# A change to a kernel

A Trainium2 kernel in raw Bass. Each change is traced through the code before it is run; then its result is given, and at the end why.

## The inputs

From the reference program:

~~~python
kernel_name = 'mk_metaformer_d1_conv_nchw128_r2_5d9802'
~~~

The reference program's inputs, by name, type and shape:

~~~text
x: float32 [4, 64, 32, 32]
L0_conv_wq: float32 [64, 64]
L0_conv_wk: float32 [64, 64]
L0_conv_wv: float32 [64, 64]
L0_conv_rel_x: float32 [4, 7]
L0_conv_rel_y: float32 [4, 7]
L0_ffn_ffn_w1: float32 [33, 19, 64, 256]
L0_ffn_ffn_b1: float32 [33, 19, 256]
L0_ffn_ffn_w2: float32 [33, 19, 256, 64]
L0_ffn_ffn_b2: float32 [33, 19, 64]
L0_ffn_wq: float32 [33, 19, 64, 64]
L0_ffn_wk: float32 [33, 19, 64, 64]
L0_ffn_wv: float32 [33, 19, 64, 64]
L0_ffn_wo: float32 [33, 19, 64, 64]
L0_ffn_attn_mask: bool [33, 19]
L0_ffn_ffn_mask: bool [33, 19]
~~~

## The kernel

This version passes the check below. Parts that the changes do not touch are left out, as marked.

~~~python
from contextlib import ExitStack
import concourse.bass as bass
from concourse import mybir
F32 = mybir.dt.float32
F32R = mybir.dt.float32r
I32 = mybir.dt.int32
U32 = mybir.dt.uint32
U8 = mybir.dt.uint8
ALU = mybir.AluOpType
ACT = mybir.ActivationFunctionType
X = mybir.AxisListType.X
P = 128
C = 64
HH, WW = 32, 32
NPOS = HH * WW
COLS = 2 * NPOS
KS, PAD = 7, 3
HP, WP = HH + 2 * PAD, WW + 2 * PAD
BR, BC = 8, 16
KR, KC = BR + KS - 1, BC + KS - 1
NKEY = KR * KC
NCH, CH = 3, 103
NPAIR = 16
TX, TY = BC - 1 + 32, BR - 1 + 32
NBLK = NPOS // (BR * BC)
NB, NOPS, HID = 33, 19, 256
NTILE = 16
NT = 2 * NTILE
NKC = NPOS // P
SCALE = float(C) ** -0.5
LN_C_EPS, LN_T_EPS = 1e-6, 1e-5
GBANK = (2, 6, 6, 6)
QBANK, VBANK, BBANK = (0, 1, 7, 7), (4, 5, 7, 7), (2, 3, 6, 7)
W2COLS = 2 * C + 2 + 1
TWICE = ((0, 0), (1, 0), (0, 1), (1, 1))
def build(nc, x, w_q, w_k, w_v, bias_tables, key_onehot, masks, ident, mean_mat, spread_mat, iotas,
          step_masks, attn_pack, ffn_w1, ffn_pack, out):
    with ExitStack() as ctx:
        def sb(name, shape, dt=F32):
            return ctx.enter_context(nc.sbuf_tensor(name, shape, dt))
        def sem(name):
            return ctx.enter_context(nc.semaphore(name))
        ps = ctx.enter_context(nc.psum_tensor("ps", [P, 8, 512], F32))
        eye = sb("eye", [P, P])
        mean_w = sb("mean_w", [P, P + 2 * 32])
        centre_w = sb("centre_w", [P, P])
        spread_w = sb("spread_w", [P, 2, P])
        idle_in = sb("idle_in", [P, 512])
        masks_xy = sb("masks_xy", [P, BR * BC])
        onehot = sb("onehot", [P, NKEY])
        wqk_bd = sb("wqk_bd", [P, P])
        wq_nat = sb("wq_nat", [C, C])
        wk_nat = sb("wk_nat", [C, C])
        wv_bd = sb("wv_bd", [P, P])
        rel_tab = sb("rel_tab", [C, TX + TY])
        tabs = sb("tabs", [P, 2, TX + TY])
        osum = sb("osum", [P, COLS])
        eps_c = sb("eps_c", [P, 2])
        ones_c = sb("ones_c", [P, 1])
        spare = sb("spare", [P, 1])
        x2 = sb("x2", [P, 2, HH, WW])
        xc = sb("xc", [P, COLS])
        sq = sb("sq", [P, COLS])
        h2 = sb("h2", [P, COLS])
        arena = sb("arena", [P, 2 * 2 * NKC * 512])
        n_v = 2 * HP * WP
        q_map = arena[:, 0:COLS].rearrange("p (a x r c) -> p a x r c", a=2, x=2, c=BC)
        q_blk = arena[:, 0:COLS].rearrange("p (a n q) -> p a n q", a=2, q=BR * BC)
        b_map = arena[:, COLS:2 * COLS].rearrange("p (a n r c) -> p a n r c", a=2, r=BR, c=BC)
# ... lines 70 to 79 left out
        masks8 = sb("masks8", [NOPS, 2, NB], U8)
# ... lines 81 to 84 left out
        table = sb("table", [1, NOPS * (NB + 1)], I32)
# ... lines 86 to 95 left out
        vk = late[:, 0:COLS].rearrange("p (b c d) -> p b c d", b=2, d=P)
        pr = late[:, COLS:2 * COLS].rearrange("p (n k) -> p n k", n=2)
        h_pad = late[:, 0:n_v].rearrange("p (a h w) -> p a h w", a=2, w=WP)
        h_in = h_pad[:, :, PAD:PAD + HH, PAD:PAD + WW]
        w1d = sb("w1d", [P, HID])
        w2p = sb("w2p", [P, W2COLS])
        hid = [arena[:, t * COLS:t * COLS + COLS].rearrange("p (a b) -> p a b", a=4) for t in range(2)]
        next_steps = nc.dram_tensor("next_steps", (NOPS, NB + 1), I32, kind="Internal").ap()
        names = """x0_loaded x1_loaded eye_loaded w_loaded c_loaded m_loaded t_loaded mean_loaded s_loaded zeroed w_zeroed eps_set
            idle_set centre_ready centred centre_copied squared var_ready std_ready normed tab_ready tab_copied q_ready q_copied
            v_ready v_copied bias_ready bias_added v_staged scores_ready
            negmax_ready exp_done rinv_ready probs_ready probs_turned pt_copied v_turned
            vk_copied pv_done mixed spread_ready row_turned dve_step op_max decided passed
            info_read ffn_done table_ready table_spilled table_loaded
            inv_ready aw_loaded fw_loaded fold_ready fold_a fold_d g_ready g_high g_low
            vo_ready vo_copied s_ready s_negmax s_exp s_rinv s_prob s_turned s_pt s_pv
            h_ready twice_set twice_ready twice_high twice_low key_high key_twin key_low key_low_twin
            hid_ready relu_act relu_dve hid_down summed stored""".split()
        S = {n: sem(n) for n in names}
# ... lines 115 to 126 left out
            def sections():
                return eng.snap(n_att, min_val=0, max_val=NB) + eng.snap(n_ffn, min_val=0, max_val=NB)
# ... lines 129 to 143 left out
                def section(mask, work, done):
                    with eng.If(eng.snap(mask, min_val=0, max_val=2) > 0):
                        work(eng.snap(n_att, min_val=0, max_val=NB),
                             eng.snap(n_ffn, min_val=0, max_val=NB),
                             eng.snap(event, min_val=0, max_val=NB),
                             eng.snap(eng.snap(step, min_val=0, max_val=NB - 1) * NOPS
                                      + eng.snap(op, min_val=0, max_val=NOPS - 1)))
                        eng.reg_add(done, done, 1)
# ... lines 152 to 155 left out
            def run(attention, feed_forward):
                eng.reg_mov(last, step)
                with eng.Fori(step, NB, stride):
                    run_event(attention, feed_forward)
                    eng.reg_alu(stride, step, last, op=ALU.subtract)
                    eng.reg_mov(last, step)
            return load_next, run, sections
        @block.sync
        def _(sp):
            sp.dma_start(mean_w[:], mean_mat).then_inc(S["mean_loaded"], 16)
            sp.dma_start(x2[0:C, 0], x_parts[0][0]).then_inc(S["x0_loaded"], 16)
            sp.dma_start(x2[0:C, 1], x_parts[1][0]).then_inc(S["x1_loaded"], 16)
            for r in range(2):
                for odd in range(2):
                    sp.dma_start(spread_w[C * r:C * r + C, odd, :],
                                 spread_mat[C * r:C * r + C, 2 * (2 * r + odd), :]).then_inc(S["s_loaded"], 16)
            sp.wait_ge(S["w_zeroed"], 1)
            for h in range(2):
                sp.dma_start(wv_bd[C * h:C * h + C, C * h:C * h + C], w_v).then_inc(S["w_loaded"], 16)
            sp.dma_start(masks_xy[:], masks).then_inc(S["c_loaded"], 16)
            sp.dma_start(onehot[:], key_onehot).then_inc(S["c_loaded"], 16)
            sp.wait_ge(S["table_ready"], 1)
            sp.dma_start(next_steps, ahead_i[:]).then_inc(S["table_spilled"], 16)
            sp.wait_ge(S["table_spilled"], 16)
            sp.dma_start(table[:], next_steps.rearrange("p n -> (p n)").unsqueeze(0)
                         ).then_inc(S["table_loaded"], 16)
            def attention(a, f, ev, row):
                sp.wait_ge(S["fold_d"], a + 1)
                sp.dma_start(wa[:], attn_pack[bass.ds(row, 1)].rearrange("o c k d -> (o c) k d")
                             ).then_inc(S["aw_loaded"], 16)
            def feed_forward(a, f, ev, row):
                sp.wait_ge(S["ffn_done"], f + 1)
                for h in range(2):
                    sp.dma_start(w1d[C * h:C * h + C, :],
                                 ffn_w1[bass.ds(row, 1)].rearrange("o c k -> (o c) k")
                                 ).then_inc(S["fw_loaded"], 16)
                sp.dma_start(w2p[:], ffn_pack[bass.ds(row, 1)].rearrange("o p k -> (o p) k")
                             ).then_inc(S["fw_loaded"], 16)
            load_next, run, sections = routing(sp)
# ... lines 195 to 197 left out
            for j in range(4):
                sp.wait_ge(S["summed"], base + j + 1)
                sp.sem_inc(S["passed"], 1)
                for h in range(2):
                    sp.dma_start(o_parts[j // 2][h][:, (j % 2) * 512:(j % 2) * 512 + 512],
                                 osum[C * h:C * h + C, j * 512:j * 512 + 512]).then_inc(S["stored"], 16)
            sp.wait_ge(S["stored"], 16 * 8)
        @block.gpsimd
        def _(pool):
            nc.gpsimd.memset(ones_c[:], 1.0)
            nc.gpsimd.memset(wv_bd[:], 0.0)
            nc.gpsimd.memset(tabs[:], 0.0)
            nc.gpsimd.memset(wqk_bd[:], 0.0).then_inc(S["w_zeroed"], 1)
            nc.gpsimd.memset(h_pad[:], 0.0)
            nc.gpsimd.memset(v_pad[:], 0.0)
            nc.gpsimd.memset(v_st[:], 0.0)
            nc.gpsimd.memset(prob[:], 0.0)
            nc.gpsimd.memset(qk_bd[:], 0.0)
            nc.gpsimd.memset(vo_bd[:], 0.0).then_inc(S["zeroed"], 1)
            for p in range(NPAIR):
                b2, hb, xb = p // 8, p % 8 // 2, p % 2
                pool.wait_ge(S["v_copied"], 2 * b2 + (1 if hb == 0 else 2))
                if p >= 2:
                    pool.wait_ge(S["v_turned"], p - 1)
                src = v_pad[:, b2:b2 + 1, BR * hb:BR * hb + KR, BC * xb:BC * xb + KC]
                nc.gpsimd.tensor_tensor(
                    v_st[:, xb, 0:NKEY].rearrange("p (a r c) -> p a r c", a=1, c=KC), src,
                    ones_c[:].unsqueeze(2).unsqueeze(3).broadcast_to([P, 1, KR, KC]), ALU.mult
                    ).then_inc(S["v_staged"], 1)
            def add_up(j):
                s = slice(j * 512, j * 512 + 512)
                nc.gpsimd.tensor_tensor(osum[:, s], x2f[:, s], h2[:, s], ALU.add
                                        ).then_inc(S["summed"], 1)
            pool.wait_ge(S["h_ready"], 4)
            for j in range(4):
                add_up(j)
        @block.tensor
        def _(pe):
            def centre(j):
                nc.tensor.matmul(ps[:, j, :], centre_w[:], x2f[:, j * 512:j * 512 + 512],
                                 start=True, stop=True).then_inc(S["centred"], 1)
            def variance(k, j):
                pe.wait_ge(S["squared"], 4 * k + j + 1)
                if j >= 2:
                    pe.wait_ge(S["h_ready" if k else "normed"], j - 1)
                for s in range(4):
                    mm = nc.tensor.matmul(ps[32 * s:32 * s + 32, 4 + 2 * (j % 2), 0:P], mean_w[:, P:P + 32],
                                          sq[:, j * 512 + P * s:j * 512 + P * s + P], start=True, stop=True)
                mm.then_inc(S["var_ready"], 1)
            def spread(k, j):
                pe.wait_ge(S["inv_ready"], 4 * k + j + 1)
                for odd in range(2):
                    for r in range(2):
                        mm = nc.tensor.matmul(ps[:, 4 + 2 * (j % 2) + r, P * odd:P * odd + P],
                                              spread_w[C * r:C * r + C, odd, :],
                                              sq[C * r:C * r + C, j * 512:j * 512 + P], start=True, stop=True)
                mm.then_inc(S["spread_ready"], 1)
            pe.wait_ge(S["idle_set"], 1)
            for i in range(3):
                nc.tensor.matmul(ps[:, 6, :], idle_in[:, 0:P], idle_in[:], start=True, stop=True)
            pe.wait_ge(S["t_loaded"], 48)
            for h in range(2):
                nc.tensor.matmul(ps[C * h:C * h + C, 7, 0:TX + TY], wq_nat[:], rel_tab[:],
                                 start=True, stop=True)
            for h in range(2):
                mm = nc.tensor.matmul(ps[C * h:C * h + C, 7, P:P + C], wq_nat[:], wk_nat[:],
                                      start=True, stop=True)
            mm.then_inc(S["tab_ready"], 1)
            for i in range(2):
                nc.tensor.matmul(ps[:, 6, :], idle_in[:, 0:P], idle_in[:], start=True, stop=True)
            def queries(j):
                pe.wait_ge(S["normed"], j + 1)
                r0 = 16 * (j % 2)
                nc.tensor.matmul(ps[:, QBANK[j], :], wqk_bd[:], h_in[:, j // 2, r0:r0 + 16, :],
                                 start=True, stop=True).then_inc(S["q_ready"], 1)
            def values(j):
                pe.wait_ge(S["normed"], 3)
                r0 = 16 * (j % 2)
                nc.tensor.matmul(ps[:, VBANK[j], :], wv_bd[:], h_in[:, j // 2, r0:r0 + 16, :],
                                 start=True, stop=True).then_inc(S["v_ready"], 1)
            def biases(a, half):
                pe.wait_ge(S["normed"], 2 + 2 * a)
                bank = BBANK[2 * a + half]
                by_row = ps[:, bank, :].rearrange("p (x n r c) -> p x n r c", x=2, n=4, r=BR)
                by_col = ps[:, bank, :].rearrange("p (x r c) -> p x r c", x=2, c=8)
                rows = h_in[:, a].rearrange("p (n r) (x c) -> p x n r c", r=BR, x=2)
                cols = h_in[:, a].rearrange("p r (x c) -> p x r c", x=2)
                for i in range(8):
                    c = 8 * half + i
                    for h in range(2):
                        nc.tensor.matmul(by_col[C * h:C * h + 32, :, :, i],
                                         tabs[:, h, BC - 1 - c:BC - 1 - c + 32], cols[:, :, :, c],
                                         start=True, stop=True)
                        mm = nc.tensor.matmul(by_row[C * h + 32:C * h + C, :, :, i, :],
                                              tabs[:, h, TX + BR - 1 - i:TX + BR - 1 - i + 32],
                                              rows[:, :, :, i, 8 * half:8 * half + 8],
                                              start=True, stop=True)
                mm.then_inc(S["bias_ready"], 1)
            pe.wait_ge(S["centre_ready"], 1)
            pe.wait_ge(S["x0_loaded"], 32)
            centre(0)
            centre(1)
            variance(0, 0)
            pe.wait_ge(S["x1_loaded"], 32)
# ... lines 302 to 305 left out
            centre(3)
            pe.wait_ge(S["tab_copied"], 4)
            spread(0, 1)
            variance(0, 2)
            pe.wait_ge(S["centre_copied"], 1)
            queries(0)
            variance(0, 3)
            pe.wait_ge(S["centre_copied"], 2)
            queries(1)
            spread(0, 2)
            pe.wait_ge(S["centre_copied"], 3)
            biases(0, 0)
            spread(0, 3)
            pe.wait_ge(S["centre_copied"], 4)
            biases(0, 1)
            def scores(p):
                a, hb, xb = p // 8, p % 8 // 2, p % 2
                blk = 4 * xb + hb
                if p >= 2:
                    pe.wait_ge(S["exp_done"], p - 1)
                for h in range(2):
                    nc.tensor.matmul(ps[:, 2 * xb + h, 0:NKEY], q_blk[C * h:C * h + C, a, blk, :],
                                     h_pad[C * h:C * h + C, a, BR * hb:BR * hb + KR, BC * xb:BC * xb + KC],
                                     start=True, stop=False)
                for h in range(2):
                    mm = nc.tensor.matmul(ps[:, 2 * xb + h, 0:NKEY], b_blk[C * h:C * h + C, a, blk, :],
                                          onehot[C * h:C * h + C, :], start=False, stop=True)
                mm.then_inc(S["scores_ready"], 1)
            def turn_values(p):
                pp = p % 2
                pe.wait_ge(S["v_staged"], p + 1)
                if p > 0:
                    pe.wait_ge(S["vk_copied"], p)
                for c in range(NCH):
                    mm = nc.tensor.transpose(ps[0:CH, 6, c * P:c * P + P],
                                             v_st[:, pp, c * CH:c * CH + CH], eye[:])
                mm.then_inc(S["v_turned"], 1)
            def turn_probs(p):
# ... lines 344 to 352 left out
            def mix(p):
# ... lines 354 to 358 left out
                for c in range(NCH):
                    for h in range(2):
                        mm = nc.tensor.matmul(ps[C * h:C * h + C, 7, 0:P],
                                              v_key[0:CH, pp, c, C * h:C * h + C],
                                              prob_t[0:CH, pp, h, c, :],
                                              start=(c == 0), stop=(c == NCH - 1))
                mm.then_inc(S["pv_done"], 1)
            pe.wait_ge(S["w_loaded"], 32)
            values(0)
            pe.wait_ge(S["c_loaded"], 32)
            pe.wait_ge(S["q_copied"], 2)
            pe.wait_ge(S["bias_added"], 2)
            scores(0)
            scores(1)
            values(1)
            biases(1, 0)
            pe.wait_ge(S["v_copied"], 2)
            turn_probs(0)
            biases(1, 1)
# ... lines 378 to 387 left out
            for p in range(2, NPAIR - 2):
# ... lines 389 to 395 left out
                if p == 6:
                    pe.wait_ge(S["q_copied"], 4)
                scores(p + 2)
                turn_values(p + 1)
                if p in (2, 3):
                    pe.wait_ge(S["q_copied"], p + 1)
                if p in (4, 5):
                    pe.wait_ge(S["v_copied"], p - 1)
                mix(p)
            def turn_row(bank, src=h2):
                nc.tensor.transpose(ps[0:1, bank, 0:P], src[:, 0:1], eye[:]).then_inc(S["row_turned"], 1)
            turn_probs(14)
            turn_row(1, x2f)
# ... lines 409 to 428 left out
            def attention(a, f, ev, row):
# ... lines 430 to 440 left out
                def twice(c, bank):
                    for h in range(2):
                        mm = nc.tensor.matmul(ps[:, bank + h, :], twice_w[C * h:C * h + C, :],
                                              h2[C * h:C * h + C, c * 512:c * 512 + 512],
                                              start=True, stop=True)
                    mm.then_inc(S["twice_ready"], 1)
                def queries(b2, c):
                    if b2 == 1:
                        pe.wait_ge(S["g_low"], 8 * a + 4 + 2 * c)
                    s0 = b2 * NPOS + c * 512
                    nc.tensor.matmul(ps[:, GBANK[2 * b2 + c], :], qk_bd[:], h2[:, s0:s0 + 512],
                                     start=True, stop=True).then_inc(S["g_ready"], 1)
                def values(b2, cs, bank):
                    for i, c in enumerate(cs):
                        s0 = b2 * NPOS + c * P
                        mm = nc.tensor.matmul(ps[:, bank + i // 4, (i % 4) * P:(i % 4) * P + P],
                                              h2[:, s0:s0 + P], vo_bd[:], start=True, stop=True)
                    mm.then_inc(S["vo_ready"], 1)
# ... lines 459 to 578 left out
        def _(act):
            def load_table(func):
                nc.scalar.activation(spare[:, 0:1], eps_c[:, 0:1], func)
            def square(k, j):
                act.wait_ge(S["centred"], 4 * k + j + 1)
                nc.scalar.activation(sq[:, j * 512:j * 512 + 512], ps[:, j, :],
                                     ACT.Square).then_inc(S["squared"], 1)
                nc.scalar.copy(xc[:, j * 512:j * 512 + 512], ps[:, j, :]).then_inc(S["centre_copied"], 1)
            def root(k, j):
                act.wait_ge(S["var_ready"], 4 * k + j + 1)
                nc.scalar.activation(sq[:, j * 512:j * 512 + P], ps[:, 4 + 2 * (j % 2), 0:P], ACT.Sqrt,
                                     bias=eps_c[:, k:k + 1]).then_inc(S["std_ready"], 1)
            act.dma_start(wq_nat[:], w_q).then_inc(S["t_loaded"], 16)
            act.dma_start(wk_nat[:], w_k).then_inc(S["t_loaded"], 16)
            act.dma_start(rel_tab[:], bias_tables).then_inc(S["t_loaded"], 16)
            act.dma_start(eye[:], ident).then_inc(S["eye_loaded"], 16)
            act.dma_start(x2[C:P, 0], x_parts[0][1]).then_inc(S["x0_loaded"], 16)
            act.dma_start(masks8[:], step_masks).then_inc(S["m_loaded"], 16)
            act.dma_start(iota[:], iotas).then_inc(S["m_loaded"], 16)
            act.dma_start(x2[C:P, 1], x_parts[1][1]).then_inc(S["x1_loaded"], 16)
            act.wait_ge(S["eps_set"], 1)
            load_table(ACT.Sqrt)
            act.wait_ge(S["w_zeroed"], 1)
            act.wait_ge(S["tab_ready"], 1)
            for h in range(2):
                nc.scalar.copy(tabs[C * h:C * h + C, h, :], ps[C * h:C * h + C, 7, 0:TX + TY]
                               ).then_inc(S["tab_copied"], 1)
                nc.scalar.copy(wqk_bd[C * h:C * h + C, C * h:C * h + C], ps[C * h:C * h + C, 7, P:P + C]
                               ).then_inc(S["tab_copied"], 1)
            square(0, 0)
            square(0, 1)
            root(0, 0)
            square(0, 2)
            root(0, 1)
            square(0, 3)
            root(0, 2)
            root(0, 3)
            load_table(ACT.Exp)
            def copy_queries(j):
                act.wait_ge(S["q_ready"], j + 1)
                r0 = 16 * (j % 2)
                nc.scalar.copy(q_map[:, j // 2, :, r0:r0 + 16, :].rearrange("p x r c -> p r x c"),
                               ps[:, QBANK[j], :].rearrange("p (r x c) -> p r x c", x=2, c=BC)
                               ).then_inc(S["q_copied"], 1)
            def copy_projected(j):
                act.wait_ge(S["v_ready"], j + 1)
                r0 = PAD + 16 * (j % 2)
                nc.scalar.copy(v_pad[:, j // 2, r0:r0 + 16, PAD:PAD + WW],
                               ps[:, VBANK[j], :].rearrange("p (r w) -> p r w", w=WW)
                               ).then_inc(S["v_copied"], 1)
            def exps(p):
# ... lines 630 to 633 left out
                for h in range(2):
                    ins = nc.scalar.activation(prob[:, pp, h, 0:NKEY], ps[:, 2 * pp + h, 0:NKEY],
                                               ACT.Exp, bias=negmax[:, pp, h:h + 1],
                                               accum_out=rowsum[:, pp, h:h + 1])
                ins.then_inc(S["exp_done"], 1)
            def copy_turned(p):
                pp = p % 2
                act.wait_ge(S["probs_turned"], p + 1)
                if p >= 2:
                    act.wait_ge(S["pv_done"], p - 1)
                for h in range(2):
                    ins = nc.scalar.copy(prob_t[0:CH, pp, h, :, :],
                                         ps[0:CH, 4 + h, 0:NCH * P].rearrange("p (c q) -> p c q", c=NCH))
                ins.then_inc(S["pt_copied"], 1)
            copy_queries(0)
            copy_queries(1)
# ... lines 650 to 675 left out
            def attention(a, f, ev, row):
                base = act.snap(NT * a)
                def twice_high(c, h, bank):
                    act.wait_ge(S["twice_ready"], 2 * a + c + 1)
                    nc.scalar.copy(h_st[:, 0, h, 0, c * 512:c * 512 + 512], ps[:, bank + h, :]
                                   ).then_inc(S["twice_high"], 1)
                def query_high(b2, c, h):
                    act.wait_ge(S["g_ready"], 4 * a + 2 * b2 + c + 1)
                    nc.scalar.copy(g_st[C * h:C * h + C, b2, h, c * 512:c * 512 + 512],
                                   ps[C * h:C * h + C, GBANK[2 * b2 + c], :]
                                   ).then_inc(S["g_high"], 1)
                def copy_values(i, b2, c0, bank, banks):
                    act.wait_ge(S["vo_ready"], 3 * a + i + 1)
                    nc.scalar.copy(vk[:, b2, c0:c0 + 4 * banks, :],
                                   ps[:, bank:bank + banks, :].rearrange("p b (c d) -> p (b c) d", c=4)
                                   ).then_inc(S["vo_copied"], 1)
                def exps(n):
                    act.wait_ge(S["s_negmax"], base + n + 1)
                    if n >= 2:
                        act.wait_ge(S["s_turned"], base + n - 1)
                    nc.scalar.activation(pr[:, n % 2, :], ps[:, 2 * (n % 2):2 * (n % 2) + 2, :],
                                         ACT.Exp, bias=negmax[:, 0, n % 2:n % 2 + 1],
                                         accum_out=rowsum[:, 0, n % 2:n % 2 + 1]
                                         ).then_inc(S["s_exp"], 1)
                def key_high(c, h):
                    rows, s0 = slice(C * h, C * h + C), c * 512
                    nc.scalar.copy(h_st[rows, 1, h, 0, s0:s0 + 512], h2[rows, NPOS + s0:NPOS + s0 + 512]
                                   ).then_inc(S["key_high"], 1)
                def key_low_twin(c, h):
                    s = slice(c * 512, c * 512 + 512)
                    act.wait_ge(S["key_low"], 4 * a + 2 * c + h + 1)
                    nc.scalar.copy(h_st[C * (1 - h):C * (1 - h) + C, 1, h, 1, s],
                                   h_f[C * h:C * h + C, 1, h, 1, s]).then_inc(S["key_low_twin"], 1)
                act.wait_ge(S["fold_ready"], a + 1)
                for h in range(2):
                    ins = nc.scalar.mul(qk_bd[C * h:C * h + C, C * h:C * h + C],
                                        ps[C * h:C * h + C, 2, 0:C], SCALE)
                ins.then_inc(S["fold_a"], 1)
                twice_high(0, 0, 4)
                query_high(0, 0, 0)
# ... lines 716 to 745 left out
                def relu(t, i):
                    c = i ^ (t // 2)
                    act.wait_ge(S["hid_ready"], 8 * f + 2 * t + i + 1)
                    if t >= 2:
                        act.wait_ge(S["hid_down"], 4 * f + t - 1)
                    nc.scalar.activation(hid[t % 2][:, c, :], ps[:, 4 * (t % 2) + c, :], ACT.Relu,
                                         bias=w2p[:, 2 * C + c:2 * C + c + 1]).then_inc(S["relu_act"], 1)
                def store(t):
                    act.wait_ge(S["hid_down"], 4 * f + t + 1)
                    act.wait_ge(S["summed"], 4)
                    nc.scalar.activation(h2[:, t * 512:t * 512 + 512], ps[:, 4 * (t % 2) + t // 2, :],
                                         ACT.Identity, bias=w2p[:, 2 * C + 2:2 * C + 3]
                                         ).then_inc(S["h_ready"], 1)
# ... lines 759 to 766 left out
        def _(dve):
            nc.vector.memset(idle_in[:], 0.0).then_inc(S["idle_set"], 1)
            nc.vector.memset(eps_c[:, 0:1], LN_C_EPS)
            nc.vector.memset(eps_c[:, 1:2], LN_T_EPS).then_inc(S["eps_set"], 1)
            dve.sem_inc(S["fold_d"], 1)
            dve.sem_inc(S["ffn_done"], 1)
            dve.wait_ge(S["mean_loaded"], 16)
            dve.wait_ge(S["eye_loaded"], 16)
            nc.vector.tensor_tensor(centre_w[:], eye[:], mean_w[:, 0:P], ALU.subtract).then_inc(S["centre_ready"], 1)
            def make_table():
                steps = [0]
                def step(ins):
                    steps[0] += 1
                    ins.then_inc(S["dve_step"], 1)
                    dve.wait_ge(S["dve_step"], steps[0])
                dve.wait_ge(S["m_loaded"], 32)
                step(nc.vector.memset(ahead[:], 4.0 * NB))
                step(nc.vector.tensor_copy(kinds[:], masks8[:]))
                step(nc.vector.scalar_tensor_tensor(kinds[:, 0, :], kinds[:, 1, :], 2.0, kinds[:, 0, :],
                                                    ALU.mult, ALU.add))
                step(nc.vector.tensor_scalar(kinds[:, 1, :], kinds[:, 0, :], 0.0, 4.0 * NB,
                                             ALU.is_equal, ALU.mult))
                step(nc.vector.tensor_tensor(kinds[:, 0, :], kinds[:, 0, :], iota[:], ALU.add))
                step(nc.vector.tensor_tensor(ahead[:, 0, 0:NB], kinds[:, 0, :], kinds[:, 1, :], ALU.max))
                by, at = 1, 0
                while by < NB:
                    step(nc.vector.tensor_tensor(ahead[:, 1 - at, 0:NB], ahead[:, at, 0:NB],
                                                 ahead[:, at, by:by + NB], ALU.min))
                    by, at = 2 * by, 1 - at
                nc.vector.tensor_copy(ahead_i[:], ahead[:, at, 0:NB + 1]).then_inc(S["table_ready"], 1)
            def inverse(k, j):
                rstd = sq[:, j * 512:j * 512 + P]
                dve.wait_ge(S["std_ready"], 4 * k + j + 1)
                nc.vector.reciprocal(rstd, rstd).then_inc(S["inv_ready"], 1)
            def scale(k, j, done="normed"):
                at, bank = j * 512, 4 + 2 * (j % 2)
                dve.wait_ge(S["centre_copied"], 4 * k + j + 1)
                dve.wait_ge(S["spread_ready"], 4 * k + j + 1)
                if k == 0:
                    r0 = 16 * (j % 2)
                    dst = h_in[:, j // 2, r0:r0 + 16, :].rearrange("p (b r) w -> p b r w", b=2)
                else:
                    dst = h2[:, at:at + 512].rearrange("p (b r w) -> p b r w", b=2, w=WW)
                nc.vector.tensor_tensor(dst,
                                        xc[:, at:at + 512].rearrange("p (b r w) -> p b r w", b=2, w=WW),
                                        ps[:, bank:bank + 2, 0:256].rearrange("p b (r w) -> p b r w", w=WW),
                                        ALU.mult).then_inc(S[done], 1)
            make_table()
            dve.wait_ge(S["zeroed"], 1)
            inverse(0, 0)
            inverse(0, 1)
            scale(0, 0)
            scale(0, 1)
            inverse(0, 2)
            inverse(0, 3)
            scale(0, 2)
            scale(0, 3)
            dve.wait_ge(S["c_loaded"], 32)
            def add_bias(a, half):
                dve.wait_ge(S["bias_ready"], 2 * a + half + 1)
                cols = slice(8 * half, 8 * half + 8)
                nc.vector.tensor_tensor(
                    b_map[:, a, :, :, cols],
                    ps[:, BBANK[2 * a + half], :].rearrange("p (n r c) -> p n r c", r=BR, c=8),
                    masks_xy.rearrange("p (n r c) -> p n r c", n=1, r=BR)[:, :, :, cols]
                    .broadcast_to([P, NBLK, BR, 8]), ALU.add).then_inc(S["bias_added"], 1)
            add_bias(0, 0)
            add_bias(0, 1)
            for h in range(2):
                for at in range(2):
                    ins = nc.vector.tensor_copy(twice_w[C * h:C * h + C, C * at:C * at + C],
                                                eye[C * h:C * h + C, C * h:C * h + C])
            ins.then_inc(S["twice_set"], 1)
            def maxima(p):
                pp = p % 2
                dve.wait_ge(S["scores_ready"], p + 1)
                nc.vector.tensor_reduce(negmax[:, pp, :], ps[:, 2 * pp:2 * pp + 2, 0:NKEY], X, ALU.max,
                                        negate=True).then_inc(S["negmax_ready"], 1)
            def normalise(p):
                pp = p % 2
                dve.wait_ge(S["exp_done"], p + 1)
                nc.vector.reciprocal(rinv[:, pp, :], rowsum[:, pp, :]).then_inc(S["rinv_ready"], 1)
                dve.wait_ge(S["rinv_ready"], p + 1)
                for h in range(2):
                    ins = nc.vector.tensor_scalar(prob[:, pp, h, 0:NKEY], prob[:, pp, h, 0:NKEY],
                                                  rinv[:, pp, h:h + 1], None, ALU.mult)
                ins.then_inc(S["probs_ready"], 1)
            def copy_values(p):
                pp = p % 2
                dve.wait_ge(S["v_turned"], p + 1)
                if p >= 2:
                    dve.wait_ge(S["pv_done"], p - 1)
                nc.vector.tensor_copy(v_key[0:CH, pp, :, :],
                                      ps[0:CH, 6, 0:NCH * P].rearrange("p (c d) -> p c d", c=NCH)
                                      ).then_inc(S["vk_copied"], 1)
            def add_mixed(p):
                b2, hb, xb = p // 8, p % 8 // 2, p % 2
                dve.wait_ge(S["pv_done"], p + 1)
                win = x2[:, b2:b2 + 1, BR * hb:BR * hb + BR, BC * xb:BC * xb + BC]
                nc.vector.tensor_tensor(win, win,
                                        ps[:, 7, 0:P].rearrange("p (a r c) -> p a r c", a=1, c=BC),
                                        ALU.add).then_inc(S["mixed"], 1)
# ... lines 869 to 907 left out
            def attention(a, f, ev, row):
                base = dve.snap(NT * a)
                chunks = dve.snap(4 * dve.snap(a + f))
                def twice_low(c, h, bank):
                    s = slice(c * 512, c * 512 + 512)
                    dve.wait_ge(S["twice_high"], 4 * a + TWICE.index((c, h)) + 1)
                    nc.vector.tensor_tensor(h_st[:, 0, h, 1, s], ps[:, bank + h, :], h_f[:, 0, h, 0, s],
                                            ALU.subtract).then_inc(S["twice_low"], 1)
                def query_low(b2, c, h):
                    dve.wait_ge(S["g_high"], 8 * a + 4 * b2 + 2 * c + h + 1)
                    s = slice(c * 512, c * 512 + 512)
                    nc.vector.tensor_tensor(g_st[C * (1 - h):C * (1 - h) + C, b2, h, s],
                                            ps[C * h:C * h + C, GBANK[2 * b2 + c], :],
                                            g_f[C * h:C * h + C, b2, h, s], ALU.subtract
                                            ).then_inc(S["g_low"], 1)
                def maxima(n):
                    dve.wait_ge(S["s_ready"], base + n + 1)
                    nc.vector.tensor_reduce(negmax[:, 0, n % 2:n % 2 + 1],
                                            ps[:, 2 * (n % 2):2 * (n % 2) + 2, :],
                                            mybir.AxisListType.XY, ALU.max, negate=True
                                            ).then_inc(S["s_negmax"], 1)
                def normalise(n):
                    dve.wait_ge(S["s_exp"], base + n + 1)
                    nc.vector.reciprocal(rinv[:, 0, n % 2:n % 2 + 1], rowsum[:, 0, n % 2:n % 2 + 1]
                                         ).then_inc(S["s_rinv"], 1)
                    dve.wait_ge(S["s_rinv"], base + n + 1)
                    nc.vector.tensor_scalar(pr[:, n % 2, :], pr[:, n % 2, :],
                                            rinv[:, 0, n % 2:n % 2 + 1], None, ALU.mult
                                            ).then_inc(S["s_prob"], 1)
                def split_key(c, h):
                    rows, s0 = slice(C * h, C * h + C), c * 512
                    s, cols = slice(s0, s0 + 512), slice(NPOS + s0, NPOS + s0 + 512)
                    nc.vector.tensor_copy(h_st[C * (1 - h):C * (1 - h) + C, 1, h, 0, s], h2[rows, cols]
                                          ).then_inc(S["key_twin"], 1)
                    dve.wait_ge(S["key_high"], 4 * a + 2 * c + h + 1)
                    nc.vector.tensor_tensor(h_st[rows, 1, h, 1, s], h2[rows, cols],
                                            h_f[rows, 1, h, 0, s], ALU.subtract).then_inc(S["key_low"], 1)
                def store(g):
                    s = slice(g * 512, g * 512 + 512)
                    dve.wait_ge(S["s_pv"], 4 * a + g + 1)
                    dve.wait_ge(S["summed"], 4)
                    nc.vector.tensor_copy(h2[:, s], ps[:, 7, :]).then_inc(S["h_ready"], 1)
                    dve.wait_ge(S["h_ready"], chunks + 5 + g)
                    nc.vector.tensor_tensor(osum[:, s], h2[:, s], x2f[:, s], ALU.add).then_inc(S["summed"], 1)
                dve.wait_ge(S["fold_ready"], a + 1)
                for h in range(2):
                    ins = nc.vector.tensor_copy(vo_bd[C * h:C * h + C, C * h:C * h + C],
                                                ps[C * h:C * h + C, 3, 0:C])
                ins.then_inc(S["fold_d"], 1)
                twice_low(0, 0, 4)
                query_low(0, 0, 0)
# ... lines 959 to 986 left out
            def feed_forward(a, f, ev, row):
                chunks = dve.snap(4 * dve.snap(a + f))
                dve.wait_ge(S["fw_loaded"], 48 * (f + 1))
                def relu(t, i):
                    c = i ^ (t // 2)
                    dve.wait_ge(S["hid_ready"], 8 * f + 2 * t + i + 1)
                    if t >= 2:
                        dve.wait_ge(S["hid_down"], 4 * f + t - 1)
                    nc.vector.tensor_scalar(hid[t % 2][:, 2 + c, :], ps[:, 4 * (t % 2) + 2 + c, :],
                                            w2p[:, 2 * C + c:2 * C + c + 1], 0.0, ALU.add, ALU.max
                                            ).then_inc(S["relu_dve"], 1)
                def add_up(t):
                    s = slice(t * 512, t * 512 + 512)
                    dve.wait_ge(S["h_ready"], chunks + 5 + t)
                    nc.vector.tensor_tensor(osum[:, s], h2[:, s], x2f[:, s], ALU.add).then_inc(S["summed"], 1)
# ... lines 1002 to 1005 left out
                        decide(a + f + 1, 6, ev)
                    if t > 0:
                        add_up(t - 1)
                dve.wait_ge(S["h_ready"], chunks + 8)
                dve.sem_inc(S["ffn_done"], 1)
                add_up(3)
            run(attention, feed_forward)
def constants():
    import numpy as np
    key_onehot = np.zeros((P, KR, KC), np.float32)
    masks = np.zeros((P, BR, BC), np.float32)
    for h in range(2):
        for k in range(KC):
            key_onehot[C * h + k, :, k] = 1.0
            for c in range(BC):
                masks[C * h + k, :, c] = 0.0 if 0 <= k - c < KS else -1e30
        for k in range(KR):
            key_onehot[C * h + 32 + k, k, :] = 1.0
            for r in range(BR):
                masks[C * h + 32 + k, r, :] = 0.0 if 0 <= k - r < KS else -1e30
    key_onehot, masks = key_onehot.reshape(P, NKEY), masks.reshape(P, BR * BC)
    ident = np.eye(P, dtype=np.float32)
    mean_mat = np.zeros((P, P + 2 * 32), np.float32)
    spread_mat = np.zeros((P, 8, P), np.float32)
    for h in range(2):
        rows = slice(C * h, C * h + C)
        mean_mat[rows, rows] = 1.0 / C
        for slot in range(2):
            at = P + 32 * slot + 16 * slot + 8 * h
            mean_mat[rows, at:at + 8] = 1.0 / C
            for j in range(4):
                spread_mat[32 * j + 16 * slot + 8 * h, 2 * j + slot, rows] = 1.0
    iotas = np.tile(4.0 * np.arange(NB, dtype=np.float32), (NOPS, 1))
    return key_onehot, masks, ident, mean_mat, spread_mat, iotas
def kernel(x, L0_conv_wq, L0_conv_wk, L0_conv_wv, L0_conv_rel_x, L0_conv_rel_y,
           L0_ffn_ffn_w1, L0_ffn_ffn_b1, L0_ffn_ffn_w2, L0_ffn_ffn_b2,
           L0_ffn_wq, L0_ffn_wk, L0_ffn_wv, L0_ffn_wo, L0_ffn_attn_mask, L0_ffn_ffn_mask):
    import numpy as np
    import concourse.bacc as bacc
    from concourse.bass_utils import run_bass_kernel_spmd
    x = np.ascontiguousarray(x)
    wq, wk, wv = (np.asarray(w) for w in (L0_conv_wq, L0_conv_wk, L0_conv_wv))
    rel_x, rel_y = np.asarray(L0_conv_rel_x), np.asarray(L0_conv_rel_y)
    tables = np.zeros((C, TX + TY), np.float32)
    half = rel_x.shape[0]
    for c in range(C):
        d = c % (2 * half)
        at = BC - 1 if d < half else TX + BR - 1
        tables[c, at:at + KS] = rel_x[d] if d < half else rel_y[d - half]
    n = NB * NOPS
    flat = lambda w: np.asarray(w).reshape((n,) + np.asarray(w).shape[2:])
    turned = lambda w: flat(w).transpose(0, 2, 1)
    attn_pack = np.ascontiguousarray(np.stack(
        [turned(L0_ffn_wq), turned(L0_ffn_wk), turned(L0_ffn_wv), flat(L0_ffn_wo)], axis=2))
    w2 = flat(L0_ffn_ffn_w2).reshape(n, 2, P, C).transpose(0, 2, 1, 3).reshape(n, P, 2 * C)
    b1 = flat(L0_ffn_ffn_b1).reshape(n, 2, P).transpose(0, 2, 1)
    b2 = np.concatenate([flat(L0_ffn_ffn_b2)] * 2, axis=1)[:, :, None]
    ffn_pack = np.ascontiguousarray(np.concatenate([w2, b1, b2], axis=2))
    key_onehot, masks, ident, mean_mat, spread_mat, iotas = constants()
    arrays = {
        "x": x,
        "w_q": np.ascontiguousarray(wq),
        "w_k": np.ascontiguousarray(wk),
        "w_v": np.ascontiguousarray(wv.T),
        "bias_tables": tables,
        "key_onehot": key_onehot, "masks": masks, "ident": ident, "mean_mat": mean_mat, "spread_mat": spread_mat,
        "iotas": iotas,
        "step_masks": np.ascontiguousarray(np.stack([np.asarray(L0_ffn_attn_mask).T,
                                                     np.asarray(L0_ffn_ffn_mask).T], axis=1)),
        "attn_pack": attn_pack,
        "ffn_w1": np.ascontiguousarray(flat(L0_ffn_ffn_w1)),
        "ffn_pack": ffn_pack,
    }
    nc = bacc.Bacc("TRN2", target_bir_lowering=False, num_devices=1)
    handles = {k: nc.dram_tensor(f"in_{k}", a.shape, mybir.dt.from_np(a.dtype), kind="ExternalInput").ap()
               for k, a in arrays.items()}
    out = nc.dram_tensor("out", x.shape, F32, kind="ExternalOutput").ap()
    build(nc, out=out, **handles)
    r = run_bass_kernel_spmd(nc, [{f"in_{k}": a for k, a in arrays.items()}], core_ids=[0])
    return r.results[0]["out"]
~~~

## The check

Each version is built for the chip and then run in the instruction-level simulator with its race detector on. The run must end, and the outputs must be finite and agree with the reference within bounds. A version can fail by a data race, a semaphore race, a deadlock, NaN or inf, wrong values, a read of memory that it has not written, or a refusal by the build. The simulator fills memory that was never written with NaN and refuses most reads of bytes that still belong to an earlier tile.

## Change 1, to the kernel above

~~~diff
--- before.py
+++ after.py
@@ -21,7 +21,8 @@
 NKEY = KR * KC
 NCH, CH = 3, 103
 NPAIR = 16
-TX, TY = BC - 1 + 32, BR - 1 + 32
+XROW, YROW = 64, 96
+TX, TY = 32 + KC - 1, 32 + KR - 1
 NBLK = NPOS // (BR * BC)
 NB, NOPS, HID = 33, 19, 256
 NTILE = 16
@@ -33,8 +34,8 @@
 QBANK, VBANK, BBANK = (0, 1, 7, 7), (4, 5, 7, 7), (2, 3, 6, 7)
 W2COLS = 2 * C + 2 + 1
 TWICE = ((0, 0), (1, 0), (0, 1), (1, 1))
-def build(nc, x, w_q, w_k, w_v, bias_tables, key_onehot, masks, ident, mean_mat, spread_mat, iotas,
-          step_masks, attn_pack, ffn_w1, ffn_pack, out):
+def build(nc, x, w_qk, w_q, w_v, bias_tables, key_onehot, masks, ident, mean_mat, spread_mat, iotas,
+          attn_mask, ffn_mask, attn_pack, ffn_w1, ffn_pack, out):
     with ExitStack() as ctx:
         def sb(name, shape, dt=F32):
             return ctx.enter_context(nc.sbuf_tensor(name, shape, dt))
@@ -46,8 +47,10 @@
         centre_w = sb("centre_w", [P, P])
         spread_w = sb("spread_w", [P, 2, P])
         idle_in = sb("idle_in", [P, 512])
+        masks_in = sb("masks_in", [P, WW])
         masks_xy = sb("masks_xy", [P, BR * BC])
-        onehot = sb("onehot", [P, NKEY])
+        onehot = sb("onehot", [P, KR, WP])
+        wqk = sb("wqk", [C, P])
         wqk_bd = sb("wqk_bd", [P, P])
         wq_nat = sb("wq_nat", [C, C])
         wk_nat = sb("wk_nat", [C, C])
@@ -102,7 +105,7 @@
         hid = [arena[:, t * COLS:t * COLS + COLS].rearrange("p (a b) -> p a b", a=4) for t in range(2)]
         next_steps = nc.dram_tensor("next_steps", (NOPS, NB + 1), I32, kind="Internal").ap()
         names = """x0_loaded x1_loaded eye_loaded w_loaded c_loaded m_loaded t_loaded mean_loaded s_loaded zeroed w_zeroed eps_set
-            idle_set centre_ready centred centre_copied squared var_ready std_ready normed tab_ready tab_copied q_ready q_copied
+            idle_set centre_ready centred centre_copied squared var_ready std_ready normed wk_turned wk_copied tab_ready tab_copied masks_set k_loaded q_ready q_copied
             v_ready v_copied bias_ready bias_added v_staged scores_ready
             negmax_ready exp_done rinv_ready probs_ready probs_turned pt_copied v_turned
             vk_copied pv_done mixed spread_ready row_turned dve_step op_max decided passed
@@ -172,8 +175,12 @@
             sp.wait_ge(S["w_zeroed"], 1)
             for h in range(2):
                 sp.dma_start(wv_bd[C * h:C * h + C, C * h:C * h + C], w_v).then_inc(S["w_loaded"], 16)
-            sp.dma_start(masks_xy[:], masks).then_inc(S["c_loaded"], 16)
-            sp.dma_start(onehot[:], key_onehot).then_inc(S["c_loaded"], 16)
+            for h in range(2):
+                for y in range(2):
+                    sp.dma_start(masks_in[C * h + 32 * y:C * h + 32 * y + 32, :],
+                                 masks[C * y:C * y + 32, :]).then_inc(S["c_loaded"], 16)
+            for h in range(2):
+                sp.dma_start(onehot[C * h:C * h + C], key_onehot[:, 0:KR, :]).then_inc(S["k_loaded"], 16)
             sp.wait_ge(S["table_ready"], 1)
             sp.dma_start(next_steps, ahead_i[:]).then_inc(S["table_spilled"], 16)
             sp.wait_ge(S["table_spilled"], 16)
@@ -256,15 +263,16 @@
             for i in range(3):
                 nc.tensor.matmul(ps[:, 6, :], idle_in[:, 0:P], idle_in[:], start=True, stop=True)
             pe.wait_ge(S["t_loaded"], 48)
+            pe.wait_ge(S["eye_loaded"], 16)
+            nc.tensor.transpose(ps[0:C, 5, 0:C], wqk[:, C:P], eye[0:C, 0:C]).then_inc(S["wk_turned"], 1)
             for h in range(2):
                 nc.tensor.matmul(ps[C * h:C * h + C, 7, 0:TX + TY], wq_nat[:], rel_tab[:],
                                  start=True, stop=True)
+            pe.wait_ge(S["wk_copied"], 1)
             for h in range(2):
                 mm = nc.tensor.matmul(ps[C * h:C * h + C, 7, P:P + C], wq_nat[:], wk_nat[:],
                                       start=True, stop=True)
             mm.then_inc(S["tab_ready"], 1)
-            for i in range(2):
-                nc.tensor.matmul(ps[:, 6, :], idle_in[:, 0:P], idle_in[:], start=True, stop=True)
             def queries(j):
                 pe.wait_ge(S["normed"], j + 1)
                 r0 = 16 * (j % 2)
@@ -286,10 +294,10 @@
                     c = 8 * half + i
                     for h in range(2):
                         nc.tensor.matmul(by_col[C * h:C * h + 32, :, :, i],
-                                         tabs[:, h, BC - 1 - c:BC - 1 - c + 32], cols[:, :, :, c],
+                                         tabs[:, h, (-c) % KC:(-c) % KC + 32], cols[:, :, :, c],
                                          start=True, stop=True)
                         mm = nc.tensor.matmul(by_row[C * h + 32:C * h + C, :, :, i, :],
-                                              tabs[:, h, TX + BR - 1 - i:TX + BR - 1 - i + 32],
+                                              tabs[:, h, TX + (-i) % KR:TX + (-i) % KR + 32],
                                               rows[:, :, :, i, 8 * half:8 * half + 8],
                                               start=True, stop=True)
                 mm.then_inc(S["bias_ready"], 1)
@@ -329,7 +337,7 @@
                                      start=True, stop=False)
                 for h in range(2):
                     mm = nc.tensor.matmul(ps[:, 2 * xb + h, 0:NKEY], b_blk[C * h:C * h + C, a, blk, :],
-                                          onehot[C * h:C * h + C, :], start=False, stop=True)
+                                          onehot[C * h:C * h + C, :, 0:KC], start=False, stop=True)
                 mm.then_inc(S["scores_ready"], 1)
             def turn_values(p):
                 pp = p % 2
@@ -365,7 +373,7 @@
                 mm.then_inc(S["pv_done"], 1)
             pe.wait_ge(S["w_loaded"], 32)
             values(0)
-            pe.wait_ge(S["c_loaded"], 32)
+            pe.wait_ge(S["k_loaded"], 32)
             pe.wait_ge(S["q_copied"], 2)
             pe.wait_ge(S["bias_added"], 2)
             scores(0)
@@ -589,16 +597,19 @@
                 nc.scalar.activation(sq[:, j * 512:j * 512 + P], ps[:, 4 + 2 * (j % 2), 0:P], ACT.Sqrt,
                                      bias=eps_c[:, k:k + 1]).then_inc(S["std_ready"], 1)
             act.dma_start(wq_nat[:], w_q).then_inc(S["t_loaded"], 16)
-            act.dma_start(wk_nat[:], w_k).then_inc(S["t_loaded"], 16)
+            act.dma_start(wqk[:], w_qk).then_inc(S["t_loaded"], 16)
             act.dma_start(rel_tab[:], bias_tables).then_inc(S["t_loaded"], 16)
             act.dma_start(eye[:], ident).then_inc(S["eye_loaded"], 16)
             act.dma_start(x2[C:P, 0], x_parts[0][1]).then_inc(S["x0_loaded"], 16)
-            act.dma_start(masks8[:], step_masks).then_inc(S["m_loaded"], 16)
+            act.dma_start(masks8[:, 0, :], attn_mask).then_inc(S["m_loaded"], 16)
+            act.dma_start(masks8[:, 1, :], ffn_mask).then_inc(S["m_loaded"], 16)
             act.dma_start(iota[:], iotas).then_inc(S["m_loaded"], 16)
             act.dma_start(x2[C:P, 1], x_parts[1][1]).then_inc(S["x1_loaded"], 16)
             act.wait_ge(S["eps_set"], 1)
             load_table(ACT.Sqrt)
             act.wait_ge(S["w_zeroed"], 1)
+            act.wait_ge(S["wk_turned"], 1)
+            nc.scalar.copy(wk_nat[:], ps[0:C, 5, 0:C]).then_inc(S["wk_copied"], 1)
             act.wait_ge(S["tab_ready"], 1)
             for h in range(2):
                 nc.scalar.copy(tabs[C * h:C * h + C, h, :], ps[C * h:C * h + C, 7, 0:TX + TY]
@@ -610,6 +621,13 @@
             root(0, 0)
             square(0, 2)
             root(0, 1)
+            act.wait_ge(S["c_loaded"], 64)
+            for h in range(2):
+                for y in range(2):
+                    rows = slice(C * h + 32 * y, C * h + 32 * y + 32)
+                    src = masks_in[rows, 0:BR].unsqueeze(2) if y else masks_in[rows, 0:BC].unsqueeze(1)
+                    nc.scalar.copy(masks_xy[rows, :].rearrange("p (r c) -> p r c", c=BC),
+                                   src.broadcast_to([32, BR, BC])).then_inc(S["masks_set"], 1)
             square(0, 3)
             root(0, 2)
             root(0, 3)
@@ -779,7 +797,7 @@
                     steps[0] += 1
                     ins.then_inc(S["dve_step"], 1)
                     dve.wait_ge(S["dve_step"], steps[0])
-                dve.wait_ge(S["m_loaded"], 32)
+                dve.wait_ge(S["m_loaded"], 48)
                 step(nc.vector.memset(ahead[:], 4.0 * NB))
                 step(nc.vector.tensor_copy(kinds[:], masks8[:]))
                 step(nc.vector.scalar_tensor_tensor(kinds[:, 0, :], kinds[:, 1, :], 2.0, kinds[:, 0, :],
@@ -821,7 +839,7 @@
             inverse(0, 3)
             scale(0, 2)
             scale(0, 3)
-            dve.wait_ge(S["c_loaded"], 32)
+            dve.wait_ge(S["masks_set"], 4)
             def add_bias(a, half):
                 dve.wait_ge(S["bias_ready"], 2 * a + half + 1)
                 cols = slice(8 * half, 8 * half + 8)
@@ -1012,18 +1030,19 @@
             run(attention, feed_forward)
 def constants():
     import numpy as np
-    key_onehot = np.zeros((P, KR, KC), np.float32)
-    masks = np.zeros((P, BR, BC), np.float32)
+    key_onehot = np.zeros((C, HP, WP), np.float32)
+    for r in range(KC):
+        key_onehot[r, :, r::KC] = 1.0
+    for r in range(KR):
+        key_onehot[YROW - XROW + r, r::KR, :] = 1.0
+    masks = np.zeros((P, WW), np.float32)
     for h in range(2):
-        for k in range(KC):
-            key_onehot[C * h + k, :, k] = 1.0
-            for c in range(BC):
-                masks[C * h + k, :, c] = 0.0 if 0 <= k - c < KS else -1e30
-        for k in range(KR):
-            key_onehot[C * h + 32 + k, k, :] = 1.0
-            for r in range(BR):
-                masks[C * h + 32 + k, r, :] = 0.0 if 0 <= k - r < KS else -1e30
-    key_onehot, masks = key_onehot.reshape(P, NKEY), masks.reshape(P, BR * BC)
+        for r in range(KC):
+            for w in range(WW):
+                masks[32 * h + r, w] = 0.0 if (r - w) % KC < KS else -1e30
+        for r in range(KR):
+            for y in range(HH):
+                masks[C + 32 * h + r, y] = 0.0 if (r - y) % KR < KS else -1e30
     ident = np.eye(P, dtype=np.float32)
     mean_mat = np.zeros((P, P + 2 * 32), np.float32)
     spread_mat = np.zeros((P, 8, P), np.float32)
@@ -1050,8 +1069,10 @@
     half = rel_x.shape[0]
     for c in range(C):
         d = c % (2 * half)
-        at = BC - 1 if d < half else TX + BR - 1
-        tables[c, at:at + KS] = rel_x[d] if d < half else rel_y[d - half]
+        table, rel, period, length, at = ((0, rel_x, KC, TX, 0) if d < half else (1, rel_y, KR, TY, TX))
+        for t in range(length):
+            if t % period < KS:
+                tables[c, at + t] = rel[d % half, t % period]
     n = NB * NOPS
     flat = lambda w: np.asarray(w).reshape((n,) + np.asarray(w).shape[2:])
     turned = lambda w: flat(w).transpose(0, 2, 1)
@@ -1064,14 +1085,14 @@
     key_onehot, masks, ident, mean_mat, spread_mat, iotas = constants()
     arrays = {
         "x": x,
+        "w_qk": np.ascontiguousarray(np.concatenate([wq.T, wk.T], axis=1)),
         "w_q": np.ascontiguousarray(wq),
-        "w_k": np.ascontiguousarray(wk),
         "w_v": np.ascontiguousarray(wv.T),
         "bias_tables": tables,
         "key_onehot": key_onehot, "masks": masks, "ident": ident, "mean_mat": mean_mat, "spread_mat": spread_mat,
         "iotas": iotas,
-        "step_masks": np.ascontiguousarray(np.stack([np.asarray(L0_ffn_attn_mask).T,
-                                                     np.asarray(L0_ffn_ffn_mask).T], axis=1)),
+        "attn_mask": np.ascontiguousarray(np.asarray(L0_ffn_attn_mask).T),
+        "ffn_mask": np.ascontiguousarray(np.asarray(L0_ffn_ffn_mask).T),
         "attn_pack": attn_pack,
         "ffn_w1": np.ascontiguousarray(flat(L0_ffn_ffn_w1)),
         "ffn_pack": ffn_pack,
~~~

### Trace

1. Hunks in order.
- Constants: XROW=64, YROW=96; TX 47→53, TY 39→45, TX+TY=98.
- Signature: `w_qk`, `attn_mask`, `ffn_mask` replace `w_k`, `step_masks`.
- SBUF: new `masks_in` [128,32], `wqk` [64,128]; `onehot` becomes [128,14,38].
- Semaphores: `wk_turned`, `wk_copied`, `masks_set`, `k_loaded` added.
- SP: four DMAs into `masks_in` on `c_loaded`, two into `onehot` on `k_loaded`.
- PE: wait `eye_loaded`, transpose of `wqk[:, C:P]` into bank 5, wait `wk_copied`; two idle matmuls into bank 6 removed.
- `biases`: windows of `tabs` start at `(-c) % KC` and `TX + (-i) % KR`.
- `scores`: moving operand `onehot[.., :, 0:KC]`.
- PE waits `k_loaded` 32 instead of `c_loaded` 32.
- ACT: loads `wqk`, two mask DMAs on `m_loaded`, copy bank 5 → `wk_nat`.
- ACT: wait `c_loaded` 64, four broadcast copies into `masks_xy`.
- DVE: `m_loaded` 48; `masks_set` 4 instead of `c_loaded` 32.
- Host: periodic `key_onehot`, `masks`, `tables`; new arrays.

2. Semaphore counts. `t_loaded`: `wq_nat`, `wqk`, `rel_tab` = 48, waited at 48. `m_loaded`: two masks plus `iota` = 48, waited at 48. `c_loaded`: 4×16 = 64, waited at 64. `k_loaded`: 2×16 = 32, waited at 32. `masks_set`: four copies, waited at 4. The Trainium skill, "DMA: Bandwidth & Descriptors", warns that a partial count on a semaphore shared by DMAs can be met by the wrong completions; each of these waits is the full total. `eye_loaded` has one DMA, 16, and PE now waits on it as DVE does. Whether left-out lines also wait on `c_loaded` or `m_loaded` is not shown.

3. The `wk_nat` chain: can it deadlock? PE transposes after `t_loaded` 48 and `eye_loaded` 16, both ACT DMAs issued before any ACT wait. ACT reaches `act.wait_ge(S["wk_turned"], 1)` after `eps_set` (DVE, early) and `w_zeroed` (Pool, early). ACT copies, increments `wk_copied`; PE runs the second matmul pair, increments `tab_ready`; ACT waits on that next. No cycle. Values: `wqk[:, 64:128]` is `wk.T`, and its transpose is `wk`, which `wk_nat` held before. Input [64,64] fp32, identity `eye[0:C, 0:C]`, output fp32 at partition 0 of PSUM: the partitions match.

4. Bank 5 and bank 7 conflicts? ACT reads `ps[0:C, 5, 0:C]` while PE writes bank 7 (`0:TX+TY`): different banks. The next writer of bank 5 is `spread(0, 0)` with r=1 (bank `4 + r`), issued on PE after `pe.wait_ge(S["wk_copied"], 1)`, so the read is complete. Bank 7: columns 0:98 and 128:192 do not overlap, and ACT reads both only after `tab_ready`, attached to the last matmul. The Trainium skill, "PSUM — Partial Sum Buffer", states matmuls start and complete in program order, so one increment covers all four. The second pair's `start=True` clears bits, not data, so columns 0:98 survive. The removed idle matmuls carried no waits or increments.

5. `masks_xy`. ACT's copies follow `c_loaded` 64. Is SP able to issue those DMAs by then? They come after `w_zeroed` only and before the `table_ready` wait, so yes. Trips: (h,y)=(0,0) writes partitions 0:32 from `masks[0:32]`; (0,1) 32:64 from `masks[64:96]`; (1,0) 64:96 from `masks[0:32]`; (1,1) 96:128 from `masks[64:96]`. All 128×32 of `masks_in` written. y=0 copy: `masks_in[rows, 0:16]` broadcast over r; y=1: `masks_in[rows, 0:8]` broadcast over c. Input and output start in the same quadrant, dim 0 untouched, zero step in a free dim. All 128 columns of every partition are written. DVE reads after `masks_set` 4; DVE's earlier `scale(0, 3)` needs `root(0, 3)`, which ACT issues after the copies, so the order holds without a cycle.

6. Mask values: does periodicity admit a wrong key? x rows: partition k in 0..21, query column c in 0..15, open if (k−c)%22 < 7. k−c ranges −15..21; negative values give 7..21 mod 22, all closed (c=15, k=0: −15→7, closed). Non-negative values are unchanged. y rows: k in 0..13, r in 0..7; k−r ≥ −7 gives 7..13 mod 14, closed. Rows 22..31 and 14..31 of each group stay 0. Same as the old mask.

7. Table windows. Old: index 15−c+k, nonzero when 0 ≤ k−c < 7, value `rel[k-c]`. New: t = (−c)%22 + k, value `rel[t % 22]` when t%22 < 7; t ≡ k−c. c=0: t=0..31. c=1: start 21, end 53 = TX, in bounds. c=15: start 7. For k ≤ 21 the result matches step 6's arithmetic. For k=22..31, c=0 gives t%22 = 0..9, now nonzero but finite; these bias rows meet `onehot` rows 22..31, which are zero. y: i=0 start 53; i=1 start 53+13=66, end 98 = TX+TY; i=7 start 60. Rows k ≥ 14 meet `onehot` rows 46..63, zero. Host index: `half = rel_x.shape[0]`, d < 2·half, so `d % half` equals d−half for the y case.

8. `onehot`. `key_onehot[r, :, r::KC]` restricted to columns 0:22 is 1 at column r only; `key_onehot[32 + r, r::KR, :]` restricted to rows 0:14 is 1 at row r only. r=0: next hit is column 22 or row 14, both outside the slice. DMA source [64,14,38] matches the destination half; 532 contiguous elements per partition. The moving operand is [64,14,22] with row step 38, 308 elements, against output `0:NKEY` of 308: each later step stays inside the 532-element row, as the Trainium skill, "SBUF — State Buffer", requires of later dims. PE reads it after `k_loaded` 32.

9. `masks8[:, 0, :]` and `[:, 1, :]`: destinations [19,33] u8, disjoint, contiguous last dim. Sources are the same transposed arrays that were stacked before, with the same dtype, so the stack axis maps to index 0 and 1 and no cast arises that the stacked load lacked. Both land before `m_loaded` 48.

10. Space. Growth per partition: `masks_in` 128, `wqk` 512, `onehot` 2128−1232 = 896, `tabs` 2×12×4 = 96, `rel_tab` 48: 1680 bytes. The total cannot be formed, since allocations on lines 70 to 95 are left out. Semaphores: about 83 names plus 4, under the 256 on the core, of which some are reserved. `tabs` is still zeroed in full by Pool before `w_zeroed`, which ACT waits on before writing its halves.

11. Weighing. Every new cross-engine read has a full-count wait before it, the periodic tables agree with the old ones on all rows that `onehot` selects, and all windows end in bounds. The riskiest new access is ACT's read of bank 5 ahead of `spread`'s write there, closed by `pe.wait_ge(S["wk_copied"], 1)`. Residual risk lies in SBUF space and the build's handling of the broadcast copy on ScalarE. The forecast is a pass.

Verdict before the run: it passes the check (chance of passing: 85 in 100).

### Result

The version passed the check. It also gave the right result on a Trainium2 chip.

## Why change 1 passed

A near version failed with a data race:

~~~text
RaceCondition: Serialization hazard (Pool instruction with Q7 core 2 writing SBUF partitions 32-47 then Pool instruction with Q7 core 0 writing SBUF partitions 32-47): the earlier instruction is Pool instruction #14 and engine Pool is only synchronized with Pool instructions through #8 when the current instruction issues; two Q7 cores both reading, or both writing, the same 16 SBUF partitions at the same time can corrupt data and hang the Pool engine (seen on trn2 hardware). Make the Pool engine wait for the earlier instruction's completion before it issues the current one.
Earlier instruction:
[cut]
~~~

From that version to this one:

~~~diff
--- before.py
+++ after.py
@@ -222,13 +222,4 @@
             nc.gpsimd.memset(qk_bd[:], 0.0)
             nc.gpsimd.memset(vo_bd[:], 0.0).then_inc(S["zeroed"], 1)
-            pool.wait_ge(S["c_loaded"], 64)
-            for h in range(2):
-                for y in range(2):
-                    rows = slice(C * h + 32 * y, C * h + 32 * y + 32)
-                    src = masks_in[rows, 0:BR].unsqueeze(2) if y else masks_in[rows, 0:BC].unsqueeze(1)
-                    ins = nc.gpsimd.tensor_tensor(
-                        masks_xy[rows, :].rearrange("p (r c) -> p r c", c=BC), src.broadcast_to([32, BR, BC]),
-                        ones_c[rows, :].unsqueeze(2).broadcast_to([32, BR, BC]), ALU.mult)
-            ins.then_inc(S["masks_set"], 1)
             for p in range(NPAIR):
                 b2, hb, xb = p // 8, p % 8 // 2, p % 2
@@ -631,4 +622,11 @@
             square(0, 2)
             root(0, 1)
+            act.wait_ge(S["c_loaded"], 64)
+            for h in range(2):
+                for y in range(2):
+                    rows = slice(C * h + 32 * y, C * h + 32 * y + 32)
+                    src = masks_in[rows, 0:BR].unsqueeze(2) if y else masks_in[rows, 0:BC].unsqueeze(1)
+                    nc.scalar.copy(masks_xy[rows, :].rearrange("p (r c) -> p r c", c=BC),
+                                   src.broadcast_to([32, BR, BC])).then_inc(S["masks_set"], 1)
             square(0, 3)
             root(0, 2)
@@ -842,5 +840,5 @@
             scale(0, 2)
             scale(0, 3)
-            dve.wait_ge(S["masks_set"], 1)
+            dve.wait_ge(S["masks_set"], 4)
             def add_bias(a, half):
                 dve.wait_ge(S["bias_ready"], 2 * a + half + 1)
~~~

The delicate place is the expansion of `masks_in` into `masks_xy` in four 32-partition pieces. Here ScalarE does it: `act.wait_ge(S["c_loaded"], 64)` covers all four loads, each copy increments `masks_set`, and `dve.wait_ge(S["masks_set"], 4)` holds `add_bias` until all four finish.

The near version ran the pieces on Pool. The deciding rule comes from the message: two Q7 cores writing the same 16 partitions need a completion wait between them. The later instruction is likely the trip h=0, y=1 (partitions 32 to 63). The earlier, #14, is likely the `vo_bd` memset: six memsets follow the one that increments `w_zeroed`, matching #8 to #14, and `c_loaded` is ordered behind Pool only through SP's `w_zeroed` wait.

The Trainium skill, "GPSIMD Engine Reference", agrees that consecutive Pool instructions are no barrier between cores.

The memsets remain in the passing kernel. No printed Pool instruction there slices partitions, so each group of 16 keeps one core. The near version on a chip: not run.

The trace in hindsight. The forecast was right; steps 2, 5 and 7 decided it. Step 11 ranked bank 5 riskiest, while the near run points to the mask expansion, whose engine choice step 5 never weighed.

Step 7: "t%22 = 0..9, now nonzero" is false; only 0..6 (k=22..28) are filled, and 7..9 stay zero. Step 10: "about 83 names" is two short; the list holds 85, so 89 after the change.

Step 4's "next writer of bank 5" is a call `spread(0, 0)` that is not printed; the `wk_copied` wait covers any later PE write. The result settles SBUF space, the broadcast copy on ScalarE, and any left-out waits on `c_loaded` or `m_loaded`.

To carry over. When a change adds a Pool instruction on a partition slice that does not start at 0, check that Pool waits for the completion of its own earlier writes to those partitions, since a wait on a DMA semaphore may not cover them. When such work sits on ScalarE with one increment per piece, check that the consumer waits for the full count.
